# A change to a kernel

A Trainium2 kernel in raw Bass. Each change is traced through the code before it is run; then its result is given, and at the end why.

## The inputs

From the reference program:

~~~python
kernel_name = 'mk_prb_d2_jaxref_r8_5a176e'
~~~

The reference program's inputs, by name, type and shape:

~~~text
L0_attn_x: float32 [8, 256, 128]
L0_attn_norm_g: float32 [128]
L0_attn_norm_b: float32 [128]
L0_attn_f_Win: float32 [512, 128]
L0_attn_f_convw: float32 [256, 1, 4]
L0_attn_f_convb: float32 [256]
L0_attn_f_Wx: float32 [40, 256]
L0_attn_f_Wdt: float32 [256, 8]
L0_attn_f_bdt: float32 [256]
L0_attn_f_Alog: float32 [256, 16]
L0_attn_f_D: float32 [256]
L0_attn_f_Wout: float32 [128, 256]
L0_attn_b_Win: float32 [512, 128]
L0_attn_b_convw: float32 [256, 1, 4]
L0_attn_b_convb: float32 [256]
L0_attn_b_Wx: float32 [40, 256]
L0_attn_b_Wdt: float32 [256, 8]
L0_attn_b_bdt: float32 [256]
L0_attn_b_Alog: float32 [256, 16]
L0_attn_b_D: float32 [256]
L0_attn_b_Wout: float32 [128, 256]
L0_ffn_W1: float32 [8, 128, 512]
L0_ffn_b1: float32 [8, 512]
L0_ffn_W2: float32 [8, 512, 128]
L0_ffn_b2: float32 [8, 128]
L0_ffn_Wr: float32 [128, 8]
L0_ffn_br: float32 [8]
L0_ffn_gamma: float32 [128]
L0_ffn_beta: float32 [128]
L1_attn_norm1_w: float32 [128]
L1_attn_norm2_w: float32 [128]
L1_attn_g_wq: float32 [128, 128]
L1_attn_g_kv_down: float32 [128, 32]
L1_attn_g_k_up: float32 [32, 32]
L1_attn_g_v_up: float32 [32, 32]
L1_attn_g_wo: float32 [128, 128]
L1_attn_l_wq: float32 [128, 128]
L1_attn_l_wk: float32 [128, 32]
L1_attn_l_wv: float32 [128, 32]
L1_attn_l_wo: float32 [128, 128]
L1_ffn_Wg: float32 [128, 8]
L1_ffn_W1: float32 [8, 128, 512]
L1_ffn_W2: float32 [8, 512, 128]
~~~

## The kernel

This version passes the check below. Parts that the changes do not touch are left out, as marked.

~~~python
from contextlib import ExitStack
import concourse.bass as bass
from concourse import mybir
from concourse.bass import ds
F32 = mybir.dt.float32
BF16 = mybir.dt.bfloat16
F16 = mybir.dt.float16
U32 = mybir.dt.uint32
ALU = mybir.AluOpType
ACT = mybir.ActivationFunctionType
AX = mybir.AxisListType
P = 128
D = 128
SEQS, SEQ = 8, 256
TOK = SEQS * SEQ
TILES = TOK // P
INNER = 256
HALVES = INNER // P
STATES = 16
RANK = 8
TAPS = 4
LN_EPS = 1e-5
RMS_EPS = 1e-6
EXPERTS = 8
HIDDEN = 512
CHUNKS = HIDDEN // P
HEADS, KV, HD = 16, 4, 8
GROUP = HEADS // KV
LAT = 32
WINDOW = 32
VW = 32
CAP = SEQ // EXPERTS
COLS = 512
PAIRS = TOK // COLS
STEPS = 2 * PAIRS
ALL = STEPS * STATES
UNITS = 2 * HALVES
GATE_STATE = 4
DEEP = 3
C_BANKS = 2
PAIRS0 = 2 * SEQS
GROUPS = 2 * SEQS // 2
GT = TILES // 4
QH, KH = GT * HEADS, GT * KV
RING = 4
NPAR = TAPS + 3 + STATES
XROWS = 3 * 2 * STATES + RANK
DT_ROW = 3 * 2 * STATES
PACK = HIDDEN + CHUNKS + HIDDEN
PACK1 = 2 * HIDDEN
R_BASE = 1
MASKED = -30000.0
SIGNALS = [
# ... lines 54 to 73 left out
def timeline():
    def events(words):
        names = [word.rstrip("0123456789") for word in words.split()]
        return [(name, *(int(c) for c in word[len(name):])) for name, word in zip(names, words.split())]
    order = events("A00 S00 A01 S01 B00 A02 S02 B01 C00 A03 S03 B02 C01 T00 B03 C02 T01 C03 T02 T03 "
                   "gate0 gate1 gate2 bias up0")
    readers = list(order)
    tensor = {5: "T10", 6: "u00 T11", 7: "u01 T12", 8: "z00 T13", 9: "z01", 11: "x0", 13: "dt00", 15: "dt01"}
    others = {0: "A10 A11", 1: "A12 A13", 2: "S10 S11", 3: "S12 S13 B10 B11", 4: "C10 C11 B12 B13", 5: "T10 C12 C13",
              6: "u00 T11", 7: "u01 T12", 8: "z00 T13", 9: "z01", 11: "x0", 12: "mid0", 13: "dt00", 15: "dt01 setup"}
    for p in range(PAIRS0):
        if p + 1 < PAIRS0:
            order.append(("up", p + 1))
        order += events(tensor.get(p, "")) + [("down", p)]
        readers += [("down", p)] + events(others.get(p, ""))
    start = len(order)
    for g in range(STEPS):
        slots = {}
        if g:
            slots[8] = ("finish", g - 1)
        if g + 1 < STEPS:
            slots.update({0: ("u", g + 1, 0), 3: ("u", g + 1, 1), 5: ("z", g + 1, 0), 6: ("z", g + 1, 1), 10: ("x", g + 1),
                          11: ("mid", g + 1), 12: ("dt", g + 1, 0), 13: ("dt", g + 1, 1)})
        for j in range(STATES):
            order.append(("spread", g * STATES + j))
            if j in slots:
                order.append(slots[j])
            order.append(("state", g * STATES + j))
    order.append(("end",))
    order.append(("finish", STEPS - 1))
    rest = [ev for ev in order[start:] if ev[0] != "spread"]
    k = 0
    while k + 1 < len(rest):
        if rest[k][0] != "state" and rest[k + 1][0] == "state":
            rest[k], rest[k + 1] = rest[k + 1], rest[k]
            k += 1
        k += 1
    return order, readers + rest
ORDER, READERS = timeline()
STAGE = {kind: {ev: n for n, ev in enumerate(ev for ev in (ORDER if kind == "T" else READERS) if ev[0] == kind)}
         for kind in "ASBCT"}
SIDE = {ev: n for n, ev in enumerate(ev for ev in ORDER if ev[0] in ("gate", "u", "z", "x", "dt", "finish"))}
def attention_timeline():
    slots = {}
    def put(at, *ev):
        slots.setdefault(at, []).append(ev)
# ... lines 120 to 136 left out
        first = [ev for ev in here if ev[0] == "turn"]
# ... lines 138 to 140 left out
BLOCKS = ((0, 0), (1, 1), (0, 1))
UNITS1 = 2 * SEQS * len(BLOCKS) * KV // 2
AT_ORDER, AT_READERS = attention_timeline()
FILL = AT_READERS[:AT_READERS.index(("unit", 0))]
assert set(FILL) == set(AT_ORDER[:len(FILL)])
AT_ORDER, AT_READERS = AT_ORDER[len(FILL):], AT_READERS[len(FILL):]
FILL_AT = {e: FILL[2 * (e - 1):2 * e if e < EXPERTS - 1 else None] for e in range(1, EXPERTS)}
TURN = {ev: n for n, ev in enumerate(ev for ev in FILL + AT_ORDER if ev[0] in ("turn", "back"))}
PREP = {ev: n for n, ev in enumerate(ev for ev in FILL + AT_ORDER if ev[0] in ("T", "L", "Q", "K", "O1", "O2"))}
def build(nc, a, out):
    with ExitStack() as ctx:
        def sb(name, shape, dt=F32):
            return ctx.enter_context(nc.sbuf_tensor(name, shape, dt))
        sem = {name: ctx.enter_context(nc.semaphore(name)) for name in SIGNALS}
        ps = ctx.enter_context(nc.psum_tensor("ps", [P, 8, 512], F32))
# ... lines 156 to 165 left out
        ident = sb("ident", [P, P])
        cols = sb("cols", [P, 4])
        par = sb("par", [P, 2, HALVES, NPAR])
        diagD = sb("diagD", [P, 2, HALVES, P])
# ... lines 170 to 173 left out
        def sb(name, shape, dt=F32):
            return l0.enter_context(nc.sbuf_tensor(name, shape, dt))
# ... lines 176 to 180 left out
        u_s = sb("u_s", [P, 2, HALVES, COLS])
        z_s = sb("z_s", [P, 2, HALVES, COLS])
        dt = sb("dt", [P, 2, HALVES, COLS])
        dtu = sb("dtu", [P, 2, HALVES, COLS])
        dt_a = sb("dt_a", [P, COLS])
        dt_b = sb("dt_b", [P, COLS])
        dtr = sb("dtr", [P, COLS])
        bc = sb("bc", [96, 2, COLS], BF16)
        bc_rest = sb("bc_rest", [96, COLS])
        bc_mid = sb("bc_mid", [96, COLS], BF16)
        b_sb = sb("b_sb", [P, DEEP, COLS])
        w_r = sb("w_r", [P, EXPERTS])
        br = sb("br", [SEQS, EXPERTS])
        b2 = sb("b2", [EXPERTS, D])
        gb = sb("gb", [P, 2, D])
        small = sb("small", [SEQS, 16, EXPERTS])
        iota8 = sb("iota8", [SEQS, EXPERTS])
# ... lines 198 to 202 left out
        cw = sb("cw", [P, 2 * SEQS])
        seqstat = sb("seqstat", [P, 2, 4, 2])
        e0 = ExitStack()
        wbuf = e0.enter_context(nc.sbuf_tensor("wbuf", [P, RING, PACK], F32))
        hT = e0.enter_context(nc.sbuf_tensor("hT", [P, 2, CHUNKS, SEQ], F32))
        e0.close()
        drive = sb("drive", [P, DEEP * HALVES, COLS])
        decay = sb("decay", [P, DEEP * HALVES, COLS])
        h = sb("h", [P, UNITS, COLS])
        hc = sb("hc", [P, DEEP * HALVES, COLS])
        yg = sb("yg", [P, HALVES, COLS])
        l0.close()
        def sb(name, shape, dt=F32):
            return ctx.enter_context(nc.sbuf_tensor(name, shape, dt))
        rope = sb("rope", [P, 2, 2, 2 * D])
        rope_k = sb("rope_k", [P, 2, 2, GT * KV * HD])
# ... lines 219 to 246 left out
        xe = sb("xe", [P, SEQS, EXPERTS, CAP])
        eo = slot[:].rearrange("p t e c -> p (t e c)")[:, 0:SEQS * 2 * D].rearrange("p (b s d) -> p b s d", b=SEQS, s=2)
        probs = sb("probs", [P, 3, KV, COLS])
        wbuf1 = sb("wbuf1", [P, RING, PACK1])
        hT1 = probs[:].rearrange("p n g c -> p (n g c)")[:, 0:2 * CHUNKS * SEQ].rearrange("p (r c n) -> p r c n", r=2, c=CHUNKS)
        heads = moe
        B_BANK, C_BANK, Y_BANK, SIDE_BANK = 0, 1, 3, 7
        PREP_BANK, TURN_BANK, AV_BANK = 6, 7, 4
        BACK_BANK = TURN_BANK
        side = ps[:, SIDE_BANK, :]
        block = ctx.enter_context(nc.Block())
        def after(eng, name, count):
            if not (isinstance(count, int) and count <= 0):
                eng.wait_ge(sem[name], count)
        def seqs(t):
            return t.rearrange("p (b t) -> p b t", t=SEQ)
        def both(ring, slot):
            return ring[:, HALVES * slot:HALVES * slot + HALVES]
        def over_halves(t):
            return t.unsqueeze(1).broadcast_to([P, HALVES, COLS])
        @block.sync
        def _(sp):
            for k in range(4):
                rows = slice(4 * k, 4 * k + 4)
                sp.dma_start(x_sb[:, rows], a["x"].rearrange("(t p) d -> p t d", p=P)[:, rows]) \
                    .then_inc(sem[f"x_loaded{k}"], 16)
            sp.dma_start(ident[:], a["ident"]).then_inc(sem["consts_loaded"], 16)
            sp.dma_start(cols[:], a["cols"]).then_inc(sem["consts_loaded"], 16)
            sp.dma_start(par[:], a["par"]).then_inc(sem["consts_loaded"], 16)
# ... lines 276 to 286 left out
            for p in range(PAIRS0):
                after(sp, "e0_down", p - RING + 1)
                e = sp.value_load(index[p // 2:p // 2 + 1, p % 2:p % 2 + 1], min_val=0, max_val=EXPERTS - 1)
                sp.dma_start(wbuf[:, p % RING], a["pack0"][ds(e, 1)].rearrange("e p n -> p (e n)")) \
                    .then_inc(sem[f"expert_loaded{p % RING}"], 16)
            sp.wait_ge(sem["side_free"], SIDE["dt", STEPS - 1, 1] + 1)
            for dst, name in ((rope, "rope"), (rope_k, "rope_k"), (masks, "masks"), (ident16, "ident16"), (w_q, "w_q"), (w_kvd, "w_kvd"),
                              (w_kvu, "w_kvu"), (w_kv, "w_kv"), (w_o, "w_o"), (w_g, "w_g"), (tri, "tri")):
# ... lines 295 to 306 left out
        def _(pool):
            pool.memset(halfc[:], -0.5).then_inc(sem["halfconst"], 1)
            pool.memset(ones8[:], 1.0).then_inc(sem["halfconst"], 1)
            pool.wait_ge(sem["halfconst"], 2)
            def rstd(use):
                after(pool, "var_done", use + 1)
                pool.tensor_tensor(stat[:, 3], stat[:, 2], halfc[:], ALU.pow).then_inc(sem["pow_done"], 1)
            def drive_state(N):
                after(pool, "b_copied", N + 1)
                after(pool, "scan_done", N - DEEP + 1)
                pool.tensor_tensor(both(drive, N % DEEP), dtu[:, N // STATES % 2], over_halves(b_sb[:, N % DEEP]), ALU.mult) \
                    .then_inc(sem["drive_ready"], 1)
            for ev in READERS:
                if ev[0] == "B":
                    rows = slice(4 * ev[2], 4 * ev[2] + 4)
                    pool.wait_ge(sem["ln_var"], STAGE["B"][ev] + 1)
                    pool.tensor_tensor(stat[:, 3, rows], stat[:, 2, rows], halfc[:, rows], ALU.pow).then_inc(sem["ln_pow"], 1)
                elif ev[0] == "state":
                    N = ev[1]
                    if N == 0:
                        pool.wait_ge(sem["dtu_ready"], HALVES)
                        drive_state(0)
                        drive_state(1)
                    if N + 2 < ALL:
                        if (N + 2) % STATES == 0:
                            pool.wait_ge(sem["dtu_ready"], HALVES * ((N + 2) // STATES + 1))
                        drive_state(N + 2)
                elif ev[0] == "dt":
                    _, g, half = ev
                    n = HALVES * g + half
                    pool.wait_ge(sem["dt_ready"], n + 1)
                    pool.wait_ge(sem["u_ready"], g + 1)
                    after(pool, "drive_ready", STATES * (g - 1))
                    pool.tensor_tensor(dtu[:, g % 2, half], dt[:, g % 2, half], u_s[:, g % 2, half], ALU.mult) \
                        .then_inc(sem["dtu_ready"], 1)
                elif ev[0] == "down" and ev[1] % 2:
                    b = ev[1] // 2
                    pool.wait_ge(sem["ln0_var"], b + 1)
                    pool.tensor_tensor(seqstat[:, b % 2, 3], seqstat[:, b % 2, 2], halfc[:, 0:2], ALU.pow) \
                        .then_inc(sem["ln0_pow"], 1)
            rstd(0)
            pool.wait_ge(sem["normed"], 1)
            pool.memset(v_ring[:], 0.0).then_inc(sem["ones_ready"], 1)
            pool.wait_ge(sem["ones_ready"], 1)
            pool.memset(v_ring[:, :, :, :, HD:HD + 1], 1.0).then_inc(sem["ones_ready"], 1)
            for ev in FILL + AT_READERS:
                if ev[0] == "rms":
                    rows = slice(GT * (ev[1] % 4), GT * (ev[1] % 4 + 1))
                    pool.wait_ge(sem["rms_var"], ev[1] + 1)
                    pool.tensor_tensor(stat[:, 3, rows], stat[:, 2, rows], halfc[:, rows], ALU.pow).then_inc(sem["rms_pow"], 1)
        @block.scalar
        def _(act):
            act.preload_act_table_set("natural_log_exp_and_others")
            def norm_part(ev):
# ... lines 361 to 365 left out
                elif kind == "T":
                    act.wait_ge(sem["ln_turned"], STAGE["T"][ev] + 1)
                    if use == 0:
                        act.activation(xnT[:, toks], ps[:, k], ACT.Copy).then_inc(sem["ln_copied"], 1)
                    else:
                        act.activation(xmT[:, toks], ps[:, 6], ACT.Identity,
                                       scale=cols[:, 0:1], bias=cols[:, 1:2]).then_inc(sem["ln_copied"], 1)
            def gelu(p):
                after(act, "e0_down", p - 1)
                for c in range(CHUNKS):
                    act.wait_ge(sem["e0_up"], 2 * p + c // 2 + 1)
                    act.activation(hT[:, p % 2, c], ps[:, 2 * (p % 2) + c // 2, (c % 2) * SEQ:(c % 2 + 1) * SEQ], ACT.Gelu,
                                   bias=wbuf[:, p % RING, HIDDEN + c:HIDDEN + c + 1]).then_inc(sem["e0_gelu"], 1)
            def side_part(ev):
# ... lines 380 to 386 left out
                elif kind == "z" and half == 0:
                    after(act, "gated", g - 1)
                    act.activation(z_s[:, g % 2, 0], side, ACT.Copy).then_inc(sem["side_free"], 1)
                elif kind == "z":
                    act.activation(z_s[:, g % 2, 1], side, ACT.Silu).then_inc(sem["side_free"], 1)
                    act.wait_ge(sem["side_free"], SIDE["z", g, 0] + 1)
                    act.activation(z_s[:, g % 2, 0], z_s[:, g % 2, 0], ACT.Silu).then_inc(sem["z_ready"], 1)
                    act.wait_ge(sem["side_free"], SIDE["u", g, 1] + 1)
                    act.activation(u_s[:, g % 2], conv[:], ACT.Silu).then_inc(sem["u_ready"], 1)
                    if g:
                        act.preload_act_table_set("natural_log_exp_and_others")
                elif kind == "x":
                    act.activation(dtr[DT_ROW:DT_ROW + RANK], ps[DT_ROW:DT_ROW + RANK, SIDE_BANK], ACT.Copy) \
                        .then_inc(sem["dtr_ready"], 1)
                    after(act, "c_spread", STATES * (g - 1))
                    act.activation(bc[:, g % 2], ps[0:96, SIDE_BANK], ACT.Copy).then_inc(sem["hi_ready"], 1)
                else:
                    n = HALVES * g + half
# ... lines 405 to 413 left out
                    act.activation(dt_a[:], dt_a[:], ACT.Ln, bias=1.0).then_inc(sem["dt_ln"], 1)
            def mid(g):
                act.wait_ge(sem["side_free"], SIDE["x", g] + 1)
                after(act, "bc_ready", g)
                act.activation(bc_mid[:], bc_rest[:], ACT.Copy).then_inc(sem["mid_ready"], 1)
            def copy_b(N):
                after(act, "b_spread", N + 1)
                after(act, "drive_ready", N - DEEP + 1)
                act.activation(b_sb[:, N % DEEP], ps[:, B_BANK], ACT.Copy).then_inc(sem["b_copied"], 1)
            def state(N):
                g, j = N // STATES, N % STATES
                lo = 0 if g >= PAIRS else 1
                if j == 0:
                    act.wait_ge(sem["dt_ready"], HALVES * (g + 1))
                    act.wait_ge(sem["a_ready"], 1)
                if N == 0:
                    act.wait_ge(sem["ln0_added"], SEQS)
                    copy_b(0)
                    copy_b(1)
                for half in range(HALVES):
                    turned = N - PAIRS * STATES
                    if N == 0:
                        act.wait_ge(sem["zero_cols"], 1)
                    elif 0 <= turned < DEEP:
                        act.wait_ge(sem["zero_cols"], 2 + turned)
                    after(act, "scan_done", N - DEEP + 1)
                    act.activation(seqs(decay[:, 2 * (N % DEEP) + half])[:, :, lo:lo + SEQ - 1],
                                   seqs(dt[:, g % 2, half])[:, :, lo:lo + SEQ - 1],
                                   ACT.Exp, scale=negA[:, g // PAIRS, half, j:j + 1]).then_inc(sem["decay_ready"], 1)
                    if half == 0 and N + 2 < ALL:
                        copy_b(N + 2)
            def gate():
                act.wait_ge(sem["gate_step"], 2)
                act.activation(small[:, 2], small[:, 1], ACT.Exp).then_inc(sem["gate_act"], 1)
                act.wait_ge(sem["gate_step"], 6)
                act.activation(small[:, 9, 0:1], small[:, 8, 0:1], ACT.Exp).then_inc(sem["gate_act"], 1)
            for ev in READERS:
# ... lines 451 to 469 left out
            for k in range(4):
                act.wait_ge(sem["turned"], k + 1)
                act.activation(xnT[:, k * 512:(k + 1) * 512], ps[:, k], ACT.Copy).then_inc(sem["turned_copied"], 1)
            act.wait_ge(sem["r_dve"], R_BASE + 2)
            act.activation(route[:, 1], route[:, 0], ACT.Exp).then_inc(sem["r_act"], 1)
# ... lines 475 to 478 left out
            def prepare(ev):
# ... lines 480 to 493 left out
                elif kind == "L":
                    act.wait_ge(sem["prep_ready"], PREP[ev] + 1)
                    act.activation(latT[:, cols_k], ps[0:LAT, PREP_BANK], ACT.Copy).then_inc(sem["prep_free"], 1)
                elif kind == "K":
                    act.wait_ge(sem["prep_ready"], PREP[ev] + 1)
                    act.wait_ge(sem["ones_ready"], 2)
                    after(act, "av_done", 2 * len(BLOCKS) * (G - 1))
                    act.activation(v_ring[:, r, :, :, 0:HD],
                                   ps[:, PREP_BANK, 0:GT * 2 * KV * HD].rearrange("p (t c) -> p t c", t=GT)[:, :, KV * HD:]
                                   .rearrange("p t (g d) -> p t g d", d=HD), ACT.Copy).then_inc(sem["v_ready"], 1)
                elif kind == "sqr":
                    act.wait_ge(sem["roped"], G + 1)
# ... lines 506 to 521 left out
                elif kind == "O1":
                    act.wait_ge(sem["prep_ready"], PREP[ev] + 1)
                    act.activation(xmT[:, cols_k], ps[:, PREP_BANK], ACT.Copy).then_inc(sem["prep_free"], 1)
            for e in range(EXPERTS):
                for c in range(CHUNKS):
# ... lines 527 to 540 left out
            def exps(U):
                t = U // 2
                heads_u = slice(2 * (U % 2), 2 * (U % 2) + 2)
                act.wait_ge(sem["scores_ready"], U + 1)
                after(act, "av_done", t - 2)
                if t >= 3 * SEQS and BLOCKS[t % 3] == (0, 1):
                    keys, width = slice(P - WINDOW, P), GROUP * WINDOW
                else:
                    keys, width = slice(0, P), COLS
                act.activation(probs[keys, t % 3, heads_u, 0:width], ps[keys, heads_u, 0:width], ACT.Exp,
                               scale=HD ** -0.5).then_inc(sem["probs_ready"], 1)
            def copy_av(n):
                act.wait_ge(sem["av_done"], 3 * (n // 2) + (3 if n % 2 else 1))
                if n >= 2:
                    act.wait_ge(sem["turn_q"], TURN["back", n - 2] + 1)
                act.activation(avT[:, n % 2], ps[:, AV_BANK + n % 2], ACT.Copy).then_inc(sem["av_copied"], 1)
            for ev in AT_READERS:
                if ev[0] == "unit":
# ... lines 559 to 564 left out
        def _(dve):
            def setup():
                dve.wait_ge(sem["consts_loaded"], 48)
                dve.tensor_tensor(spreadf[:], ident[0:96, 0:32], ident[0:96, 32:64], ALU.add).then_inc(sem["spread_ready"], 1)
                dve.wait_ge(sem["spread_ready"], 1)
                dve.tensor_tensor(spread_w[:], spreadf[:], ident[0:96, 64:96], ALU.add).then_inc(sem["spread_ready"], 1)
                for dr in range(2):
                    for half in range(HALVES):
                        dve.tensor_scalar(diagD[:, dr, half], ident[:], par[:, dr, half, TAPS + 2:TAPS + 3], None,
                                          ALU.mult).then_inc(sem["diag_ready"], 1)
                dve.wait_ge(sem["a_exp"], 1)
                dve.tensor_scalar(negA[:], negA[:], -1.0, None, ALU.mult).then_inc(sem["a_ready"], 1)
            def bcast(t):
                return t.unsqueeze(2).broadcast_to([P, TILES, D])
# ... lines 579 to 598 left out
                def over(t):
                    return t.unsqueeze(2).broadcast_to([P, 4, D])
# ... lines 601 to 625 left out
            def side_part(ev):
# ... lines 627 to 653 left out
                elif kind == "dt":
                    dve.wait_ge(sem["dt_ln"], HALVES * g + half + 1)
                    after(dve, "decay_ready", STATES * HALVES * (g - 1))
                    dve.tensor_tensor(dt[:, g % 2, half], dt_a[:], dt_b[:], ALU.add).then_inc(sem["dt_ready"], 1)
            def scan(N):
                dve.wait_ge(sem["decay_ready"], HALVES * (N + 1))
                dve.wait_ge(sem["drive_ready"], N + 1)
                after(dve, "hc_ready", N - 1)
                turn = slice(None, None, -1) if N // STATES >= PAIRS else slice(None)
                def line(ring, slot):
                    return both(ring, slot).rearrange("p k c -> p (k c)")[:, turn]
                dve.tensor_tensor_scan(line(h, N % 2), line(decay, N % DEEP), line(drive, N % DEEP), 0.0,
                                       ALU.mult, ALU.add).then_inc(sem["scan_done"], 1)
            def times_c(N):
                dve.wait_ge(sem["scan_done"], N + 1)
                dve.wait_ge(sem["c_spread"], N + 1)
                after(dve, "y_added", HALVES * (N - DEEP + 1))
                dve.tensor_tensor(both(hc, N % DEEP), both(h, N % 2), over_halves(ps[:, C_BANK + N % C_BANKS]), ALU.mult) \
                    .then_inc(sem["hc_ready"], 1)
            def zero_boundary(slots, col):
                dve.memset(decay[:, slots].rearrange("p k (b t) -> p k b t", t=SEQ)[:, :, :, col:col + 1], 0.0) \
                    .then_inc(sem["zero_cols"], 1)
            def state(N):
                if N == 0:
                    zero_boundary(slice(0, DEEP * HALVES), 0)
                    dve.wait_ge(sem["zero_cols"], 1)
                scan(N)
                if N:
                    times_c(N - 1)
                if N > STATES and N % STATES == GATE_STATE:
                    gate_y(N // STATES - 1)
                if PAIRS * STATES - DEEP <= N < PAIRS * STATES:
                    dve.wait_ge(sem["scan_done"], N + 1)
                    zero_boundary(slice(HALVES * (N % DEEP), HALVES * (N % DEEP) + HALVES), SEQ - 1)
            def gate_y(g):
                dve.wait_ge(sem["y_added"], STATES * HALVES * (g + 1))
                if g:
                    dve.wait_ge(sem["side_ready"], SIDE["finish", g - 1] + 1)
                dve.tensor_tensor(yg[:], ps[:, Y_BANK + HALVES * (g % 2):Y_BANK + HALVES * (g % 2) + HALVES], z_s[:, g % 2],
                                  ALU.mult).then_inc(sem["gated"], 1)
            def finish(ev):
                g = ev[1]
                rows = slice(4 * (g % PAIRS), 4 * (g % PAIRS) + 4)
                dve.wait_ge(sem["side_ready"], SIDE[ev] + 1)
                if g >= PAIRS:
                    dve.wait_ge(sem["side_free"], SIDE["finish", g - PAIRS] + 1)
                else:
                    dve.wait_ge(sem["ln0_added"], SEQS)
                dve.tensor_tensor((x_sb if g >= PAIRS else acc)[:, rows], acc[:, rows],
                                  side.rearrange("p (t d) -> p t d", d=D), ALU.add).then_inc(sem["side_free"], 1)
            def gate():
                step = [0]
                def link(ins):
                    step[0] += 1
                    ins.then_inc(sem["gate_step"], 1)
                    dve.wait_ge(sem["gate_step"], step[0])
                s = small
                dve.wait_ge(sem["gate_weights_loaded"], 96)
                dve.wait_ge(sem["side_ready"], SIDE["gate", 0] + 1)
                dve.scalar_tensor_tensor(out=s[:, 0], in0=side[0:SEQS, 0:EXPERTS], scalar=1.0 / SEQ, in1=br[:],
                                         op0=ALU.mult, op1=ALU.add).then_inc(sem["side_free"], 1)
                dve.wait_ge(sem["side_free"], SIDE["gate", 0] + 1)
                link(dve.tensor_reduce(s[:, 3, 0:1], s[:, 0], AX.X, ALU.max))
                link(dve.tensor_scalar(s[:, 1], s[:, 0], s[:, 3, 0:1], None, ALU.subtract))
                dve.wait_ge(sem["gate_act"], 1)
                link(dve.tensor_reduce(s[:, 3, 1:2], s[:, 2], AX.X, ALU.add))
                link(dve.reciprocal(s[:, 3, 2:3], s[:, 3, 1:2]))
                link(dve.tensor_scalar(s[:, 4], s[:, 2], s[:, 3, 2:3], None, ALU.mult))
                dve.max(s[:, 5], s[:, 4]).then_inc(sem["cw_ready"], 1)
                dve.wait_ge(sem["cw_ready"], 1)
                link(dve.tensor_tensor(s[:, 8, 0:1], s[:, 5, 1:2], s[:, 5, 0:1], ALU.subtract))
                dve.max_index(index[:], s[:, 5], s[:, 4]).then_inc(sem["index_ready"], 1)
                dve.wait_ge(sem["index_ready"], 1)
                link(dve.tensor_copy(s[:, 6], index[:]))
                dve.wait_ge(sem["gate_act"], 2)
                link(dve.tensor_scalar(s[:, 10, 0:1], s[:, 9, 0:1], 1.0, None, ALU.add))
                link(dve.reciprocal(s[:, 11, 0:1], s[:, 10, 0:1]))
                link(dve.tensor_tensor(s[:, 11, 1:2], s[:, 11, 0:1], s[:, 9, 0:1], ALU.mult))
                for k in range(2):
                    link(dve.tensor_scalar(s[:, 12 + k], iota8[:], s[:, 6, k:k + 1], s[:, 11, k:k + 1],
                                           ALU.is_equal, ALU.mult))
                link(dve.tensor_tensor(s[:, 14], s[:, 12], s[:, 13], ALU.add))
                link(dve.tensor_tensor(wdiag[:], ident[0:SEQS, 0:SEQS].unsqueeze(2).broadcast_to([SEQS, SEQS, 2]),
                                       s[:, 11, 0:2].unsqueeze(1).broadcast_to([SEQS, SEQS, 2]), ALU.mult))
                assert step[0] == 14
            def gate_copy(k):
                dve.wait_ge(sem["side_ready"], SIDE["gate", k] + 1)
                if k == 1:
                    dve.tensor_copy(cwT[:], side[0:EXPERTS, 0:SEQS]).then_inc(sem["side_free"], 1)
                else:
                    dve.tensor_copy(cw[:], side[:, 0:2 * SEQS]).then_inc(sem["side_free"], 1)
# ... lines 745 to 771 left out
                def over(t):
                    return t.unsqueeze(2).broadcast_to([P, 2, D])
                def link(k, ins):
                    ins.then_inc(sem["ln0_step"], 1)
                    dve.wait_ge(sem["ln0_step"], 8 * b + k)
# ... lines 777 to 788 left out
            for ev in READERS:
# ... lines 790 to 808 left out
                elif ev[0] == "setup":
                    setup()
            dve.wait_ge(sem["side_free"], SIDE["finish", STEPS - 1] + 1)
            layernorm(0, x_sb[:], xn[:])
            step = [R_BASE]
            def link(ins):
                step[0] += 1
                ins.then_inc(sem["r_dve"], 1)
                dve.wait_ge(sem["r_dve"], step[0])
            def per_expert(t):
                return t.unsqueeze(2).broadcast_to([P, TILES, EXPERTS])
# ... lines 820 to 910 left out
            def copy_turned(b, part):
                dve.wait_ge(sem["turn_q"], TURN["turn", b, part] + 1)
                if part == 0:
                    after(dve, "scores_ready", 6 * (b - 1))
                    ins = dve.tensor_copy(kT[:, b % 2], ps[:, TURN_BANK, 0:SEQ])
                else:
                    ins = dve.tensor_copy(qT[:, b % 2, :, (part - 1) * P:part * P],
                                          ps[:, TURN_BANK].rearrange("p (j n) -> p j n", n=P))
                ins.then_inc(sem["turn_copied"], 1)
            def fill(e):
                for ev in FILL_AT.get(e, ()):
                    if ev[0] == "turn":
                        copy_turned(ev[1], ev[2])
                    else:
                        prepare(ev)
# ... lines 926 to 937 left out
            def head_out(n):
                o = ps[:, BACK_BANK].rearrange("p (j g d) -> p g j d", j=GROUP, g=KV)
                dve.wait_ge(sem["turn_q"], TURN["back", n] + 1)
                if n >= 2:
                    dve.wait_ge(sem["turn_copied"], TURN["back", n - 2] + 1)
                dve.reciprocal(den[:, n % 2].rearrange("p (g j) -> p g j", g=KV), o[:, :, :, HD]) \
                    .then_inc(sem["den_done"], 1)
                dve.wait_ge(sem["den_done"], n + 1)
                dve.tensor_tensor(heads[:, n % TILES].rearrange("p (g j d) -> p g j d", g=KV, j=GROUP),
                                  o[:, :, :, 0:HD],
                                  den[:, n % 2].rearrange("p (g j) -> p g j", g=KV).unsqueeze(3)
                                  .broadcast_to([P, KV, GROUP, HD]), ALU.mult).then_inc(sem["turn_copied"], 1)
# ... lines 950 to 957 left out
        def _(pe):
            def side_free(ev):
                after(pe, "side_free", SIDE[ev])
            pe.wait_ge(sem["consts_loaded"], 48)
            def norm_part(ev):
                _, use, k = ev
                pe.wait_ge(sem["ln_done"], STAGE["C"]["C", use, k] + 1)
                if use and k:
                    pe.wait_ge(sem["ln_copied"], STAGE["T"]["T", 1, k - 1] + 1)
                bank = 6 if use else k
                for t in range(4):
                    last = pe.transpose(ps[:, bank, t * P:(t + 1) * P], (xm if use else xn)[:, 4 * k + t], ident[:])
                last.then_inc(sem["ln_turned"], 1)
            def project(ev):
                kind, g, half = (*ev, 0)[:3]
                dr = g // PAIRS
                toks = slice((g % PAIRS) * COLS, (g % PAIRS + 1) * COLS)
                side_free(ev)
                if kind in "uz":
                    c = (kind == "z") * INNER + half * P
                    pe.wait_ge(sem["mamba_weights_loaded"], 64)
                    pe.wait_ge(sem["ln_copied"], STAGE["T"]["T", 1, g % PAIRS] + 1)
                    last = pe.matmul(side, w_in[:, dr, c:c + P], xmT[:, toks], start=True, stop=True)
                elif kind == "x":
                    pe.wait_ge(sem["u_ready"], g + 1)
                    for h2 in range(HALVES):
                        last = pe.matmul(ps[0:XROWS, SIDE_BANK], w_x[:, dr, h2], u_s[:, g % 2, h2],
                                         start=(h2 == 0), stop=(h2 == HALVES - 1))
                else:
                    pe.wait_ge(sem["dtr_ready"], g + 1)
                    last = pe.matmul(side, w_dt[DT_ROW:DT_ROW + RANK, dr, half * P:(half + 1) * P],
                                     dtr[DT_ROW:DT_ROW + RANK], start=True, stop=True)
                last.then_inc(sem["side_ready"], 1)
            def add_y(N):
                g = N // STATES
                if N % STATES == 0:
                    after(pe, "gated", g - 1)
                    for half in range(HALVES):
                        pe.matmul(ps[:, Y_BANK + 2 * (g % 2) + half], diagD[:, g // PAIRS, half], u_s[:, g % 2, half],
                                  start=True, stop=True, skip_group_check=True)
                pe.wait_ge(sem["hc_ready"], N + 1)
                for half in range(HALVES):
                    pe.matmul(ps[:, Y_BANK + 2 * (g % 2) + half], ident[:], hc[:, 2 * (N % DEEP) + half], start=False, stop=True,
                              skip_group_check=True).then_inc(sem["y_added"], 1)
            def spread_b(N):
                g, j = N // STATES, N % STATES
                if j == 0:
                    pe.wait_ge(sem["bc_ready"], g + 1)
                after(pe, "b_copied", N)
                pe.matmul(ps[:, B_BANK], spread_w[:, j:j + 1].broadcast_to([96, P]), bc[:, g % 2],
                          start=True, stop=True).then_inc(sem["b_spread"], 1)
            def spread(N):
                g, j = N // STATES, N % STATES
                if N == 0:
                    pe.wait_ge(sem["spread_ready"], 2)
                    pe.wait_ge(sem["diag_ready"], 4)
                    pe.wait_ge(sem["e0_added"], PAIRS0)
                    spread_b(0)
                    spread_b(1)
                if N + 2 < ALL:
                    spread_b(N + 2)
                after(pe, "hc_ready", N - C_BANKS + 1)
                pe.matmul(ps[:, C_BANK + N % C_BANKS], spread_w[:, STATES + j:STATES + j + 1].broadcast_to([96, P]),
                          bc[:, g % 2], start=True, stop=True).then_inc(sem["c_spread"], 1)
            def finish(ev):
                g = ev[1]
                side_free(ev)
                pe.wait_ge(sem["gated"], g + 1)
                for t in range(4):
                    for half in range(HALVES):
                        last = pe.matmul(side[:, t * D:(t + 1) * D], yg[:, half, t * P:(t + 1) * P],
                                         w_out[:, g // PAIRS, half], start=(half == 0), stop=(half == HALVES - 1))
                last.then_inc(sem["side_ready"], 1)
            def gate(ev):
                side_free(ev)
                if ev[1] == 0:
                    pe.wait_ge(sem["pool_mean"], 4)
                    pe.wait_ge(sem["gate_weights_loaded"], 96)
                    last = pe.matmul(side[0:SEQS, 0:EXPERTS], pooled[:], w_r[:], start=True, stop=True)
                elif ev[1] == 1:
                    pe.wait_ge(sem["gate_step"], 14)
                    last = pe.transpose(side[0:EXPERTS, 0:SEQS], small[:, 14], ident[0:SEQS, 0:SEQS])
                else:
                    pe.wait_ge(sem["halfconst"], 2)
                    last = pe.matmul(side[:, 0:2 * SEQS], ones8[:], wdiag[:].rearrange("p b k -> p (b k)"),
                                     start=True, stop=True)
                last.then_inc(sem["side_ready"], 1)
            def up(p):
                r, k = p % RING, p % 2
                x = xnT[:, p // 2 * SEQ:(p // 2 + 1) * SEQ]
                pe.wait_ge(sem[f"expert_loaded{r}"], 16 * (p // RING + 1))
                after(pe, "e0_gelu", CHUNKS * (p - 1))
                for c in range(CHUNKS):
                    last = pe.matmul(ps[:, 2 * k + c // 2, (c % 2) * SEQ:(c % 2 + 1) * SEQ],
                                     wbuf[:, r, c * P:(c + 1) * P], x, start=True, stop=True)
                    if c % 2:
                        last.then_inc(sem["e0_up"], 1)
# ... lines 1055 to 1068 left out
            def bias():
                pe.wait_ge(sem["side_free"], SIDE["gate", 2] + 1)
                for b in range(SEQS):
                    last = pe.matmul(ps[:, 4 + b // 4, (b % 4) * D:(b % 4 + 1) * D], cwT[:, b:b + 1].broadcast_to([EXPERTS, P]),
                                     b2[:], start=True, stop=True)
                last.then_inc(sem["bias_ready"], 1)
            for ev in ORDER:
                if ev[0] == "spread":
                    spread(ev[1])
                elif ev[0] == "state":
                    if ev[1] >= DEEP:
                        add_y(ev[1] - DEEP)
                elif ev[0] in ("u", "z", "x", "dt"):
                    project(ev)
                elif ev[0] == "finish":
                    finish(ev)
                elif ev[0] == "end":
                    for N in range(ALL - DEEP, ALL):
                        add_y(N)
                elif ev[0] == "T":
                    norm_part(ev)
# ... lines 1090 to 1111 left out
            pe.matmul(ps[:, 5, 64:128], tri[:, 1], mask16[:, 0::2], start=True, stop=False)
            pe.matmul(ps[:, 5, 64:128], tri[:, 0], mask16[:, 1::2], start=False, stop=True).then_inc(sem["r_pe"], 1)
            pe.wait_ge(sem["r_dve"], R_BASE + 13)
            for k in range(4):
# ... lines 1116 to 1127 left out
            def prepare(ev):
# ... lines 1129 to 1134 left out
                elif kind == "O1":
                    pe.wait_ge(sem["turn_copied"], TURN["back", GT * (G + 1) - 1] + 1)
                if kind == "L":
                    last = pe.matmul(ps[0:LAT, PREP_BANK], w_kvd[:], xmT[:, k * GT * P:(k + 1) * GT * P], start=True, stop=True)
# ... lines 1139 to 1168 left out
            def up(e):
                pe.wait_ge(sem[f"expert_loaded{e % RING}"], 16 * (PAIRS0 // RING + e // RING + 1))
                after(pe, "e_gelu", CHUNKS * (e - 1))
                for c in range(CHUNKS):
                    last = pe.matmul(ps[:, 2 * (e % 2) + c // 2, (c % 2) * SEQ:(c % 2 + 1) * SEQ],
                                     wbuf1[:, e % RING, c * P:(c + 1) * P], xe[:, :, e],
                                     start=True, stop=True)
                    if c % 2:
                        last.then_inc(sem["e_up"], 1)
            def down(e):
                pe.wait_ge(sem["e_gelu"], CHUNKS * (e + 1))
                after(pe, "e_out", e - 1)
                for c in range(CHUNKS):
                    last = pe.matmul(ps[:, 4 + e % 2, 0:SEQ], wbuf1[:, e % RING, HIDDEN + c * D:HIDDEN + (c + 1) * D],
                                     hT1[:, e % 2, c], start=(c == 0), stop=(c == CHUNKS - 1))
                last.then_inc(sem["e_down"], 1)
# ... lines 1185 to 1253 left out
            def turn_back(n):
                pe.wait_ge(sem["av_copied"], n + 1)
                after(pe, "turn_copied", TURN["back", n])
                for j in range(GROUP):
                    last = pe.transpose(ps[:, BACK_BANK, j * P:(j + 1) * P], avT[:, n % 2, j * P:(j + 1) * P], ident[:])
                last.then_inc(sem["turn_q"], 1)
# ... lines 1260 to 1272 left out
    def mamba(p):
        w = {k: np.asarray(v[f"L0_attn_{p}_{k}"]) for k in ("Win", "convw", "convb", "Wx", "Wdt", "bdt", "Alog", "D", "Wout")}
        per = np.concatenate([w["convw"][:, 0], w["convb"][:, None], w["bdt"][:, None], w["D"][:, None], w["Alog"]], 1)
        bc = w["Wx"][RANK:].T
        return {
            "par": per.reshape(HALVES, P, NPAR).transpose(1, 0, 2),
            "w_in": w["Win"].T,
            "w_x": np.concatenate([bc, bc, bc, w["Wx"][:RANK].T], 1).reshape(HALVES, P, XROWS).transpose(1, 0, 2),
            "w_dt": w["Wdt"].T,
            "w_out": w["Wout"].T.reshape(HALVES, P, D).transpose(1, 0, 2),
        }
# ... lines 1284 to 1306 left out
def constants():
# ... lines 1308 to 1312 left out
    for base in (1000000.0, 10000.0):
# ... lines 1314 to 1317 left out
        ropes.append([np.tile(t, (1, HEADS)).reshape(2, P, D).transpose(1, 0, 2).reshape(P, 2 * D) for t in (cos, sin)])
# ... lines 1319 to 1330 left out
def kernel(**inputs):
# ... lines 1332 to 1337 left out
    for name, a in layouts(inputs).items():
        a = _np.ascontiguousarray(a)
        arrays[f"in_{name}"] = a
        args[name] = nc.dram_tensor(f"in_{name}", a.shape, _mybir.dt.from_np(a.dtype), kind="ExternalInput").ap()
    out = nc.dram_tensor("out", (TOK, D), F32, kind="ExternalOutput").ap()
# ... lines 1343 to 1346 left out
~~~

## The check

Each version is built for the chip and then run in the instruction-level simulator with its race detector on. The run must end, and the outputs must be finite and agree with the reference within bounds. A version can fail by a data race, a semaphore race, a deadlock, NaN or inf, wrong values, a read of memory that it has not written, or a refusal by the build. The simulator fills memory that was never written with NaN and refuses most reads of bytes that still belong to an earlier tile.

## Change 1, to the kernel above

~~~diff
--- before.py
+++ after.py
@@ -37,6 +37,9 @@
 UNITS = 2 * HALVES
 GATE_STATE = 4
 DEEP = 3
+DRIVES = 4
+B_RING = 4
+AHEAD = 3
 C_BANKS = 2
 PAIRS0 = 2 * SEQS
 GROUPS = 2 * SEQS // 2
@@ -90,10 +93,10 @@
     for g in range(STEPS):
         slots = {}
         if g:
-            slots[8] = ("finish", g - 1)
+            slots[7] = ("finish", g - 1)
         if g + 1 < STEPS:
-            slots.update({0: ("u", g + 1, 0), 3: ("u", g + 1, 1), 5: ("z", g + 1, 0), 6: ("z", g + 1, 1), 10: ("x", g + 1),
-                          11: ("mid", g + 1), 12: ("dt", g + 1, 0), 13: ("dt", g + 1, 1)})
+            slots.update({0: ("u", g + 1, 0), 2: ("u", g + 1, 1), 5: ("z", g + 1, 0), 6: ("z", g + 1, 1), 9: ("x", g + 1),
+                          10: ("mid", g + 1), 11: ("dt", g + 1, 0), 13: ("dt", g + 1, 1)})
         for j in range(STATES):
             order.append(("spread", g * STATES + j))
             if j in slots:
@@ -188,7 +191,7 @@
         bc = sb("bc", [96, 2, COLS], BF16)
         bc_rest = sb("bc_rest", [96, COLS])
         bc_mid = sb("bc_mid", [96, COLS], BF16)
-        b_sb = sb("b_sb", [P, DEEP, COLS])
+        b_sb = sb("b_sb", [P, B_RING, COLS])
         w_r = sb("w_r", [P, EXPERTS])
         br = sb("br", [SEQS, EXPERTS])
         b2 = sb("b2", [EXPERTS, D])
@@ -206,7 +209,7 @@
         wbuf = e0.enter_context(nc.sbuf_tensor("wbuf", [P, RING, PACK], F32))
         hT = e0.enter_context(nc.sbuf_tensor("hT", [P, 2, CHUNKS, SEQ], F32))
         e0.close()
-        drive = sb("drive", [P, DEEP * HALVES, COLS])
+        drive = sb("drive", [P, DRIVES * HALVES, COLS])
         decay = sb("decay", [P, DEEP * HALVES, COLS])
         h = sb("h", [P, UNITS, COLS])
         hc = sb("hc", [P, DEEP * HALVES, COLS])
@@ -313,8 +316,8 @@
                 pool.tensor_tensor(stat[:, 3], stat[:, 2], halfc[:], ALU.pow).then_inc(sem["pow_done"], 1)
             def drive_state(N):
                 after(pool, "b_copied", N + 1)
-                after(pool, "scan_done", N - DEEP + 1)
-                pool.tensor_tensor(both(drive, N % DEEP), dtu[:, N // STATES % 2], over_halves(b_sb[:, N % DEEP]), ALU.mult) \
+                after(pool, "scan_done", N - DRIVES + 1)
+                pool.tensor_tensor(both(drive, N % DRIVES), dtu[:, N // STATES % 2], over_halves(b_sb[:, N % B_RING]), ALU.mult) \
                     .then_inc(sem["drive_ready"], 1)
             for ev in READERS:
                 if ev[0] == "B":
@@ -325,12 +328,13 @@
                     N = ev[1]
                     if N == 0:
                         pool.wait_ge(sem["dtu_ready"], HALVES)
-                        drive_state(0)
-                        drive_state(1)
-                    if N + 2 < ALL:
-                        if (N + 2) % STATES == 0:
-                            pool.wait_ge(sem["dtu_ready"], HALVES * ((N + 2) // STATES + 1))
-                        drive_state(N + 2)
+                        for first in range(DRIVES - 1):
+                            drive_state(first)
+                    M = N + DRIVES - 1
+                    if M < ALL:
+                        if M % STATES == 0:
+                            pool.wait_ge(sem["dtu_ready"], HALVES * (M // STATES + 1))
+                        drive_state(M)
                 elif ev[0] == "dt":
                     _, g, half = ev
                     n = HALVES * g + half
@@ -418,8 +422,8 @@
                 act.activation(bc_mid[:], bc_rest[:], ACT.Copy).then_inc(sem["mid_ready"], 1)
             def copy_b(N):
                 after(act, "b_spread", N + 1)
-                after(act, "drive_ready", N - DEEP + 1)
-                act.activation(b_sb[:, N % DEEP], ps[:, B_BANK], ACT.Copy).then_inc(sem["b_copied"], 1)
+                after(act, "drive_ready", N - B_RING + 1)
+                act.activation(b_sb[:, N % B_RING], ps[:, B_BANK], ACT.Copy).then_inc(sem["b_copied"], 1)
             def state(N):
                 g, j = N // STATES, N % STATES
                 lo = 0 if g >= PAIRS else 1
@@ -428,8 +432,8 @@
                     act.wait_ge(sem["a_ready"], 1)
                 if N == 0:
                     act.wait_ge(sem["ln0_added"], SEQS)
-                    copy_b(0)
-                    copy_b(1)
+                    for first in range(AHEAD):
+                        copy_b(first)
                 for half in range(HALVES):
                     turned = N - PAIRS * STATES
                     if N == 0:
@@ -440,8 +444,8 @@
                     act.activation(seqs(decay[:, 2 * (N % DEEP) + half])[:, :, lo:lo + SEQ - 1],
                                    seqs(dt[:, g % 2, half])[:, :, lo:lo + SEQ - 1],
                                    ACT.Exp, scale=negA[:, g // PAIRS, half, j:j + 1]).then_inc(sem["decay_ready"], 1)
-                    if half == 0 and N + 2 < ALL:
-                        copy_b(N + 2)
+                    if half == 0 and N + AHEAD < ALL:
+                        copy_b(N + AHEAD)
             def gate():
                 act.wait_ge(sem["gate_step"], 2)
                 act.activation(small[:, 2], small[:, 1], ACT.Exp).then_inc(sem["gate_act"], 1)
@@ -662,7 +666,7 @@
                 turn = slice(None, None, -1) if N // STATES >= PAIRS else slice(None)
                 def line(ring, slot):
                     return both(ring, slot).rearrange("p k c -> p (k c)")[:, turn]
-                dve.tensor_tensor_scan(line(h, N % 2), line(decay, N % DEEP), line(drive, N % DEEP), 0.0,
+                dve.tensor_tensor_scan(line(h, N % 2), line(decay, N % DEEP), line(drive, N % DRIVES), 0.0,
                                        ALU.mult, ALU.add).then_inc(sem["scan_done"], 1)
             def times_c(N):
                 dve.wait_ge(sem["scan_done"], N + 1)
@@ -1012,10 +1016,10 @@
                     pe.wait_ge(sem["spread_ready"], 2)
                     pe.wait_ge(sem["diag_ready"], 4)
                     pe.wait_ge(sem["e0_added"], PAIRS0)
-                    spread_b(0)
-                    spread_b(1)
-                if N + 2 < ALL:
-                    spread_b(N + 2)
+                    for first in range(AHEAD):
+                        spread_b(first)
+                if N + AHEAD < ALL:
+                    spread_b(N + AHEAD)
                 after(pe, "hc_ready", N - C_BANKS + 1)
                 pe.matmul(ps[:, C_BANK + N % C_BANKS], spread_w[:, STATES + j:STATES + j + 1].broadcast_to([96, P]),
                           bc[:, g % 2], start=True, stop=True).then_inc(sem["c_spread"], 1)
~~~

### Trace

1. The hunks, in order.
   - Constants `DRIVES = 4`, `B_RING = 4`, `AHEAD = 3`.
   - Timeline slots: finish 8→7, u1 3→2, x 10→9, mid 11→10, dt0 12→11; u0, z0, z1 and dt1 stay.
   - `b_sb` grows from 3 to 4 slots, 2 KiB per partition more.
   - `drive` grows from 6 to 8 columns of 2 KiB, 4 KiB more.
   - Pool `drive_state`: waits and indices use DRIVES and B_RING; the lead grows from 2 to 3 states.
   - ScalarE `copy_b`: reuse wait and index use B_RING; the lead is 3.
   - VectorE `scan` reads `drive` at `N % DRIVES`.
   - TensorE `spread`: the B broadcast leads by 3, bank `B_BANK`.

2. The rings. `copy_b(N)` writes slot N%4 after `drive_ready >= N-3`, so drive N-4, the last reader of that slot, is done. `drive_state(N)` writes drive slot N%4 after `scan_done >= N-3`, so scan N-4 is done, and reads b slot N%4 after `b_copied >= N+1`. `scan(N)` waits `drive_ready >= N+1`. For N=4: copy waits 1, drive waits 1. For N=127: 124 and 124. These close.

3. The B bank. `spread_b(N)` waits `b_copied >= N`, and `copy_b(N)` waits `b_spread >= N+1`. One bank is handed back and forth, so the longer lead cannot overwrite it.

4. Which `bc` does the spread at lead 3 read? At N=16g+13, `spread_b(16(g+1))` has j=0 and waits `bc_ready >= g+2`. TensorE's order in group g is spread(j), slot event, state(j). At j=13 spread comes before the slot event `("dt", g+1, 1)`. `bc_ready` for g+1 needs x at slot 9 (TensorE), then hi, mid and the final parts on ScalarE and VectorE. The x matmul is issued at slot 9, before spread 13. Before the change the lead of 2 met this wait at j=14.

5. Does that wait deadlock? READERS is built by taking the non-spread events and swapping each slot event with the state following it. In `rest`, slot event at j sits before state(j); the swap places it after state(j), and k then advances by 2. For adjacent slot events: [z0, s5, z1, s6] becomes s5, z0, s6, z1. So readers run event j after state j. Mid after state 10, dt0 after state 11, dt1 after state 13. The loop also handles group boundaries: state 15, then u at slot 0, then state 0, giving s0, u. The setup is consistent.

6. ScalarE's chain in group g: state(13) calls `copy_b(16(g+1))` after its first decay. That waits `b_spread`, which waits `bc_ready g+2`. `bc_ready` is produced by the left-out VectorE `side_part`, after `mid_ready` probably. x and mid on ScalarE come after states 9 and 10, before state 13. On VectorE the x and mid events also come after states 9 and 10, before 13. VectorE state(13) needs only scan 13 and times_c 12. TensorE is blocked at the beginning of spread 13, before c_spread 13, and VectorE at mid needs times_c up to 9, whose c_spread 9 is issued. This closes.

7. Pool. Reader order: state N calls `drive_state(N+3)`; state(13) waits `dtu_ready >= HALVES*(g+2)`, that is both halves of g+1. `dtu_ready` increments come from Pool's own `elif ev[0] == "dt"` branch. The second half is `("dt", g+1, 1)`, placed in slot 13. By step 5 READERS put it after state 13. So at state(13) Pool meets `M = 16`, `M % STATES == 0`, and waits `dtu_ready >= 4` while only dt(1,0), placed after state 11, has run: initial 2 plus 1 gives 3. Is this a self-deadlock? In the old code N+2=16 at state 14, with dt1 after state 13: fine. The new case needs the swap checked exactly.

8. The loop on group 0, tracing k. The first `rest` entry is `("u",1,0)`, since j=0's slot precedes state 0: rest = u0, s0, s1, u1, s2, s3, s4, z0, s5, z1, s6, s7, s8, x, s9, mid, s10, dt0, s11, s12, dt1, s13, s14, s15. (Finish exists only for g≥1.)
   - k=0: (u0, s0) swap to s0, u0; k becomes 1, then 2.
   - k=2: (s1, u1) does not match; k=3: (u1, s2) swap, k=5.
   - k=5: s3; k=6: s4; k=7: (z0, s5) swap, k=9: (z1, s6) swap, k=11.
   - s7, s8, then k=13: (x, s9) swap, k=15: (mid, s10) swap, k=17: (dt0, s11) swap, k=19: s12, k=20: (dt1, s13) swap.

   The result ends s12, s13, dt1, s14, s15. Pool thus executes state 13 before dt1.

9. Can any other engine raise `dtu_ready`? The printed increments of `dtu_ready` are only the Pool `tensor_tensor` into `dtu`. The name and data belong to Pool, and the Pool block is printed in full from `halfc` to the last loop. The pre-loop group 0 pair is `dt00` and `dt01` in `others`, at p=13 and p=15, giving 2 before state 0. After state 11, dt(1,0) gives 3. At state 13 the target is `HALVES * (16 // 16 + 1)` = 4. Pool's own queue holds the fourth increment behind the wait, so it is never met.

10. The neighbours of the stall. Drives 0 to 15 are issued, so VectorE can scan through 15 and then needs `drive_ready >= 17` for scan 16. ScalarE reaches `copy_b(20)` at the latest and waits for `drive_ready >= 17`; TensorE stops behind `hc_ready` and `b_copied`. Everything stops with `dtu_ready` at 3.

11. Remaining places, briefly. dt1 being late on TensorE too: spread 13 precedes it, and spread 13's `bc_ready` does not involve dt. `bc` reuse: ScalarE's x at slot 9 waits `c_spread >= 16(g-1)` with x for g+1 giving 16g, which covers C spreads of g-1. B spreads of g-1 came earlier on TensorE. `finish` at slot 7 on TensorE waits `gated >= g`, produced by VectorE state 4, so it closes. VectorE's finish 7 follows state 7.
   Space: the growth is 6 KiB per partition in the layer 0 area; the total cannot be formed because the declarations are partly left out, so a refusal for space stays open but unsupported.

12. Weighing. The drive and B rings close by `scan_done`, `drive_ready` and `b_copied`. The Pool wait in state 13 stands ahead of the only instruction that can satisfy it, on every schedule, since one engine's waits are in program order. The forecast is a hang in group 0 at N=13, with the semaphore at 3 against 4. The left-out `side_part` lines cannot alter it.

Verdict before the run: it deadlocks (chance of passing: 3 in 100).

### Result

The version deadlocked.

~~~text
DeadlockException: Deadlock detected!
simulate(): machine quiescent with 22 timeline(s) still parked — deadlock:
  Core 0: PL waits for an instruction of its own.
  Core 0: PL is stuck at I-434 (EventSemaphore, just before kernel.py:320): dtu_ready (Sem152) is 3 and must be >= 4. PL I-438 (TensorTensor, kernel.py:344) would add 1, but comes 3 instructions after this wait, on the same engine; 12 more instructions would add to it.
  Core 0: ACT is stuck at I-1235 (Activation, kernel.py:426): drive_ready (Sem157) is 16 and must be >= 17. PL I-435 (TensorTen
~~~

## Trying a fix

Steps 7 to 9 found it: PL's wait for `dtu_ready` 4, with the count at 3, precedes PL's own I-438 that would add one. ACT's `drive_ready` 16 against 17 follows; the message is cut after that. The second `dt` event must precede state 13, so slot 12 supplies it.

~~~diff
--- before.py
+++ after.py
@@ -97,5 +97,5 @@
         if g + 1 < STEPS:
             slots.update({0: ("u", g + 1, 0), 2: ("u", g + 1, 1), 5: ("z", g + 1, 0), 6: ("z", g + 1, 1), 9: ("x", g + 1),
-                          10: ("mid", g + 1), 11: ("dt", g + 1, 0), 13: ("dt", g + 1, 1)})
+                          10: ("mid", g + 1), 11: ("dt", g + 1, 0), 12: ("dt", g + 1, 1)})
         for j in range(STATES):
             order.append(("spread", g * STATES + j))
~~~

The swap in `timeline` now yields state 12, dt1, state 13, so Pool raises `dtu_ready` to 4 before its wait. TensorE issues dt1 after spread 12, needing only dt0's release after state 11, which closes. `SIDE` counts keep their order. No buffer changes in size. The layer 1 loads behind `SIDE["dt", STEPS - 1, 1]` may start earlier, and change 1's 6 KiB shift could meet left-out overlays; those are the remaining risks. Chance of passing: 77 in 100.

The patched version passed the check.

The run confirms that slot 12 cures the fault; the patched version was not run on a chip. `DRIVES`, `B_RING` and `AHEAD` stay at change 1's values, and what is given up is one of the two states that stood between the two `dt` events. For dt1, `project` also waits `pe.wait_ge(sem["dtr_ready"], g + 1)`, but dt0 waited for the same count earlier on TensorE, so that wait adds nothing. That dt0's release closes rests on left-out lines of `side_part`; the pass bears it out. Setting `DRIVES = 3` would move the wait to state 14 instead, at the cost of the longer drive lead.

## Why change 1 failed

The deciding rule comes from the code and the message: a wait holds back the later instructions of its own Pool queue. Before the change the lead of 2 put the wait in state 14, after `("dt", g + 1, 1)` in slot 13. The printed order would hang a chip too; the Trainium skill's page on debugging hangs names unsatisfiable semaphore waits as a cause. Not run on a chip.

The trace in hindsight. The cause was reached correctly, and steps 7 to 9 decided it. Step 10's bound of `copy_b(20)` matches the message.

Step 10 is false in "TensorE stops behind `hc_ready` and `b_copied`". `copy_b` waits on `b_spread` before `drive_ready`, so ScalarE's stop shows that `spread_b(20)` had already passed `b_copied >= 20`. Only `hc_ready` likely holds TensorE, at 15 against 16, since `times_c(15)` follows the stalled `scan(16)`.

Steps 4 and 6 guessed at the left-out `side_part` for `bc_ready`; ScalarE's wait shows that group 1's `bc` came through. Space, left open in step 11, was no obstacle: the failing version was simulated, and the patched version, with the same buffers, passed.

To carry over. When a producer's lead over a ring grows, recompute the state at which it first needs the next group's data, and where the same queue issues the instructions that make that data, check that it issues them before that state, in the order after any reordering pass.
